# A change to a kernel

A Trainium2 kernel in Tile. Each change is traced through the code before it is run; then its result is given, and at the end why.

## The inputs

From the reference program:

~~~python
kernel_name = 'mk_adj_ffn_d1_adj_1024_ff8b70'
def setup_inputs(seed: int = 0):
    np.random.seed(seed)
    _w = jnp.asarray
    def _rec_inputs():
        import jax
        import jax.numpy as jnp
        _gk = jax.random.key(seed)
        x = -0.0002928 + 1 * jax.random.normal(jax.random.fold_in(_gk, 1), (128, 128, 1024), jnp.float32)
        _a = jax.random.bernoulli(jax.random.fold_in(_gk, 2), 0.03125, (128, 128, 128))
        adj = _a.astype(jnp.int32)
        return x, adj
    x, adj = _rec_inputs()
    def _L0_gnn_setup():
        import jax, jax.numpy as jnp
        import numpy as np
        NEG_INF = -9000000000000000.0
        ALPHA = 0.2
        H, F = (16, 64)
        key = jax.random.key(seed)
        k1, k2, k3, k4, k5 = jax.random.split(key, 5)
        B, N, D = (8, 512, 1024)
        h = jax.random.normal(k1, (B, N, D), dtype=jnp.float32)
        adj = jax.random.randint(k2, (B, N, N), 0, 2, dtype=jnp.int32)
        adj_weight = jax.random.uniform(k3, (B, N, N), dtype=jnp.float32)
        W = jax.random.normal(k4, (1, D, D), dtype=jnp.float32) * (1.414 * (6.0 / (2 * D)) ** 0.5)
        a = jax.random.normal(k5, (1, H, 2 * F, 1), dtype=jnp.float32) * 0.1
        return {'h': h, 'adj': adj, 'adj_weight': adj_weight, 'W': W, 'a': a}
    _L0_gnn_all = _L0_gnn_setup()
    _L0_gnn_in = {k: v for k, v in _L0_gnn_all.items() if k in ('W', 'a', )}
    del _L0_gnn_all
    def _L0_ffn_setup():
        import jax, jax.numpy as jnp
        import numpy as np
        B, L, H = (32, 512, 1024)
        E, R, TOP_K = (8, 16, 2)
        def _gates(cls, router_w):
            logits = jnp.einsum('bh,eh->be', cls, router_w)
            top_vals, top_idx = jax.lax.top_k(logits, TOP_K)
            mask = jnp.full_like(logits, -jnp.inf)
            rows = jnp.arange(logits.shape[0])[:, None]
            mask = mask.at[rows, top_idx].set(top_vals)
            return jax.nn.softmax(mask, axis=1)
        key = jax.random.key(seed)
        k1, k2, k3, k4 = jax.random.split(key, 4)
        x = jax.random.normal(k1, (B, L, H), dtype=jnp.float32)
        router_w = jax.random.normal(k2, (E, H), dtype=jnp.float32) * 0.02
        lora_down = jax.random.normal(k3, (E, R, H), dtype=jnp.float32) * (1.0 / np.sqrt(H))
        lora_up = jax.random.normal(k4, (E, H, R), dtype=jnp.float32) * (1.0 / np.sqrt(R))
        return {'x': x, 'router_w': router_w, 'lora_down': lora_down, 'lora_up': lora_up}
    _L0_ffn_all = _L0_ffn_setup()
    _L0_ffn_in = {k: v for k, v in _L0_ffn_all.items() if k in ('router_w', 'lora_down', 'lora_up', )}
    del _L0_ffn_all
    return {
        "x": x,
        "adj": adj,
        "L0_gnn_W": _L0_gnn_in["W"],
        "L0_gnn_a": _L0_gnn_in["a"],
        "L0_ffn_router_w": _L0_ffn_in["router_w"],
        "L0_ffn_lora_down": _L0_ffn_in["lora_down"],
        "L0_ffn_lora_up": _L0_ffn_in["lora_up"],
    }
~~~

## The kernel

This version passes the check below. Parts that the changes do not touch are left out, as marked.

~~~python
from contextlib import ExitStack
import concourse.bass as bass
import concourse.tile as tile
from concourse import mybir
from concourse.masks import make_identity
from concourse._compat import with_exitstack
F32 = mybir.dt.float32
F32R = mybir.dt.float32r
I32 = mybir.dt.int32
U32 = mybir.dt.uint32
U16 = mybir.dt.uint16
AF = mybir.ActivationFunctionType
ALU = mybir.AluOpType
AX = mybir.AxisListType
NEG_INF = -9000000000000000.0
NO_ENTRY = -3.0e38
ALPHA = 0.2
# ... lines 18 to 33 stand in the diff
    ctx: ExitStack,
    tc: tile.TileContext,
    x: bass.AP,
    x_t: bass.AP,
    adj: bass.AP,
    adj_t: bass.AP,
    w: bass.AP,
    w_t: bass.AP,
    a_t: bass.AP,
    router_c: bass.AP,
    down_t: bass.AP,
    router_t: bass.AP,
    up_t: bass.AP,
    out: bass.AP,
):
    nc = tc.nc
    B, N, D = x.shape
    P = 128
    KC = D // P
    KH = KC // 2
    F = 64
    H = D // F
    ER = up_t.shape[0]
    E = router_t.shape[1]
    R = ER // E
    TOP = 2
    GR = TOP * R
    HALF = 512
    NH = D // HALF
    HPH = HALF // F
    CPH = HALF // P
    NG, _, G, _ = adj.shape
    RP = P // G
    RD = D // RP
    QC = HALF // 2
    HPQ = QC // F
    QE = QC + HPQ
    assert N == P and ER == P and E == 8 and G == 4 and G * GR == P
    const = ctx.enter_context(tc.tile_pool(name="const", bufs=1))
    work = ctx.enter_context(tc.tile_pool(name="work", bufs=2))
    small = ctx.enter_context(tc.tile_pool(name="small", bufs=3))
    ps_w = ctx.enter_context(tc.tile_pool(name="ps_w", bufs=1, space=bass.MemoryType.PSUM))
    singles = ExitStack()
    ps_m = singles.enter_context(tc.tile_pool(name="ps_m", bufs=4, space=bass.MemoryType.PSUM))
    ctx.enter_context(tc.manual_schedule(engines={
        mybir.EngineType.PE, mybir.EngineType.DVE, mybir.EngineType.Activation,
        mybir.EngineType.Pool, mybir.EngineType.SP}))
    X, XT, MV, RSTD, WH, SC, PARTS, PH, SUMS, ATT, TT, ACC = ({} for _ in range(12))
    INNER, OTHER, DOES, HALVES = ({} for _ in range(4))
    GRP = {}
    dram = ctx.enter_context(tc.tile_pool(name="dram", bufs=1, space=bass.MemoryType.DRAM))
    table = dram.tile([E * P, KC * R], F32, name="table")
    router_table = dram.tile([P, E * KC], F32, name="router_table")
    B11, B21, B22, T1, T2, T3, NT4 = range(7)
    w_sb = const.tile([P, 7, KH, 2, QE], F32, name="w_sb")
# ... lines 89 to 100 stand in the diff
        nc.gpsimd.tensor_tensor(of["t2"], of["t3"], of["b11"], ALU.add)
        nc.gpsimd.tensor_tensor(of["nt4"], of["b21"], of["t2"], ALU.subtract)
        nc.gpsimd.tensor_tensor(of["t1"], of["b22"], of["t2"], ALU.subtract)
    def double(name):
        HALVES["left"] = None
        return ps_d.tile([P, 2, HALF], F32, tag="pd", name=name)
    def single(name):
        if ps_d is None:
            return ps_m.tile([P, HALF], F32, tag="pm", name=name)
        if HALVES["left"] is None:
            two = double(name)
            HALVES["left"] = two[:, 1]
            return two[:, 0]
        left, HALVES["left"] = HALVES["left"], None
        return left
    ps_d = None
    def in_two(t):
        return t.rearrange("p (j c) -> p j c", j=2)
    def load_x(q):
        for i in (2 * q, 2 * q + 1):
            X[i] = work.tile([P, D], F32, tag="x", name="xn", bufs=10)
            nc.sync.dma_start(X[i], x[i])
    def load_xt(q):
        XT[q] = work.tile([P, 2, KC, P], F32, tag="xt", name="xt")
        for t in range(2):
            nc.sync.dma_start(XT[q][:, t], x_t[2 * q + t])
    def load_counts(g):
        adj_i = work.tile([P, G, N], I32, tag="adj_i", name="adj_i", bufs=1)
        nc.sync.dma_start(adj_i, adj[g])
        GRP[g] = {"adj_i": adj_i}
    def load_adj(g):
        adj_f = work.tile([P, G, N], F32R, tag="adj_f", name="adj_f")
        nc.gpsimd.dma_start(adj_f, adj_t[g])
# ... lines 134 to 140 stand in the diff
    for k in range(0, KH, 2):
        nc.sync.dma_start(w_sb[:, B11, k:k + 2], w[:, 0, k:k + 2])
    nc.sync.dma_start(w_sb[:, B21], w[:, 1])
    nc.sync.dma_start(xt[:, 0, KH:KC], x_t[0, :, KH:KC])
    nc.sync.dma_start(xt[:, 1], x_t[1])
    for i, b in ((2, B22), (3, T1)):
        nc.sync.dma_start(w_sb[:, b], w[:, i])
    for i in range(2):
        X[i] = work.tile([P, D], F32, tag="x", name="xn", bufs=10)
    nc.sync.dma_start(X[0], x[0])
    wt_sb = work.tile([P, KH, D], F32, tag="y_t", name="wt_sb", bufs=1)
    wt_at = [wt_sb[:, c] for c in range(KH)]
    wt_at += [work.tile([P, D], F32, tag="x", name="wt", bufs=10) for _ in range(KH)]
    nc.sync.dma_start(wt_sb, w_t[:, 0:KH])
    for c in range(KH, KC):
        nc.sync.dma_start(wt_at[c], w_t[:, c])
    nc.sync.dma_start(X[1], x[1])
# ... lines 158 to 164 stand in the diff
        nc.sync.dma_start(router_k, router_c)
        nc.sync.dma_start(down_sb, down_t)
    mean_of, sum_of = (work.tile([P, P], F32, tag="dn", name=n) for n in ("mean_of", "sum_of"))
    nc.vector.memset(mean_of, 1.0 / D)
    nc.vector.memset(sum_of, 1.0 / 32)
    def stay_busy(n, of):
        idle = single("idle")[:, 0:P]
        for _ in range(n):
            nc.tensor.matmul(idle, of, of, start=True, stop=True)
    stay_busy(9, mean_of)
    ident = const.tile([P, P], F32, name="ident")
# ... lines 176 to 182 stand in the diff
    of_graph = const.tile([P, G], F32, name="of_graph")
    nc.vector.tensor_reduce(of_graph, ident.rearrange("p (g r) -> p g r", g=G), AX.X, ALU.add)
    slot = const.tile([P, G * TOP], F32, name="slot")
    nc.vector.tensor_reduce(slot, ident.rearrange("p (j r) -> p j r", r=R), AX.X, ALU.add)
    order = const.tile([P, E], F32, name="order")
    for e in range(E):
        nc.vector.memset(order[:, e:e + 1], float(E - e))
    own_order = const.tile([P, 1], F32, name="own_order")
    at_slot = small.tile([P, G * TOP], F32, tag="own", name="at_slot", bufs=2)
    nc.vector.tensor_tensor(at_slot, slot, order, ALU.mult)
    nc.vector.tensor_reduce(own_order, at_slot, AX.X, ALU.add)
    a_two = work.tile([P, KC, 32], F32, tag="up", name="a_two", bufs=1)
    w_mean, ROWS = [], []
    def place_a():
        nc.vector.memset(a_two, 0.0)
        for half in range(2):
            for f in range(2):
                rows, chunks = slice(f * F, (f + 1) * F), slice(half * KH, (half + 1) * KH)
                nc.vector.tensor_tensor(a_two[rows, chunks, 2 * half + f],
                                        a_cols[rows, 0, chunks], a_cols[rows, 1, chunks], ALU.add)
    def fourths(*parts):
        sizes = [rows[0].free_size() for rows in parts]
        pc = single("pc")[:, 0:sum(sizes)]
        at = 0
        for rows, n in zip(parts, sizes):
            for u in range(2):
                for c in range(KH):
                    nc.tensor.matmul(pc[c * 32:(c + 1) * 32, at:at + n], mean_of[:, 0:32],
                                     rows[u * KH + c], start=(u == 0), stop=(u == 1),
                                     tile_position=(0, c * 32))
            at += n
        part = work.tile([P, HALF], F32, tag="hp", name="part")[:, 0:at]
        nc.scalar.copy(part, pc)
        return part
    def partial_means(h):
        return fourths([w_at(h, k)[:, :, MAIN] for k in range(KC)])
    def column_means(part):
        pc = single("w_mean")
        nc.tensor.matmul(pc, sum_of, part, start=True, stop=True)
        w_mean.append(in_two(pc))
    def center_block(h, b):
        part = w_sb[:, b, :, :, MAIN]
        nc.vector.tensor_tensor(part, part, w_mean[h][:, None].to_broadcast(part.shape),
                                ALU.subtract)
    def score_rows(n, half):
        if half == 0:
            ROWS.append(single("rows"))
        for t in range(KH):
            c = half * KH + t
# ... lines 232 to 234 left out
    def center_rows():
# ... lines 236 to 241 left out
        nc.vector.tensor_scalar(less, less, -1.0 / D, None, op0=ALU.mult)
        turned = work.tile([P, NH, HALF], F32, tag="tt", name="score_rows")
# ... lines 244 to 246 left out
    def turn_rows(turned):
        for u in range(2):
            pt = single("cols").rearrange("p (k n) -> p k n", k=KH)
            for k in range(KH):
                nc.tensor.transpose(pt[:, k], turned[:, u, k * P:(k + 1) * P], ident)
            for half in range(2):
                nc.scalar.copy(
                    a_two[:, u * KH:(u + 1) * KH, half * HPH:(half + 1) * HPH].rearrange(
                        "p k (t f) -> p k t f", f=2),
                    pt.rearrange("p k (t r) -> p k t r", t=KH)[:, :, :, 2 * half:2 * half + 2])
    def score_columns():
        def own(u, h):
            return a_two[:, u * KH:(u + 1) * KH, h * HPH:(h + 1) * HPH].rearrange(
                "p k (j c) -> p k j c", j=2)
        of = {b: w_sb[:, b, :, :, SCORES] for b in range(7)}
        b11, b21, b22, b12 = own(0, 0), own(1, 0), own(1, 1), own(0, 1)
        nc.gpsimd.tensor_copy(of[B11], b11)
        nc.gpsimd.tensor_tensor(of[T3], b22, b12, ALU.subtract)
        nc.gpsimd.tensor_tensor(of[T2], of[T3], b11, ALU.add)
        nc.gpsimd.tensor_copy(of[B21], b21)
        nc.gpsimd.tensor_tensor(of[T1], b22, of[T2], ALU.subtract)
        nc.gpsimd.tensor_copy(of[B22], b22)
        nc.gpsimd.tensor_tensor(of[NT4], b21, of[T2], ALU.subtract)
    def first_scores():
        ps = single("ps")[:, 0:2 * P]
        for u in range(2):
            for c in range(KH):
                k = u * KH + c
                nc.tensor.matmul(ps[c * 32:(c + 1) * 32], a_two[:, k], xt[:, :, k],
                                 start=(u == 0), stop=(u == 1), tile_position=(0, c * 32))
        part = work.tile([P, 2, P], F32, tag="hp", name="part")
        nc.scalar.copy(part, ps.rearrange("p (t n) -> p t n", t=2))
        return part
    def turn_scores(part):
        ps = single("ps")
        for t in range(2):
            nc.tensor.matmul(ps[:, t * H:(t + 1) * H], part[:, t], fold, start=True, stop=True)
        SC[0] = small.tile([P, 2, H], F32, tag="sc0", name="sc0", bufs=1)
        nc.scalar.copy(SC[0], ps[:, 0:2 * H].rearrange("p (t h) -> p t h", t=2))
    def table_parts():
        return fourths([down_sb.rearrange("p e r k -> p k (e r)")[:, k] for k in range(KC)])
# ... lines 288 to 292 left out
    def experts(part, sums):
        nonlocal down_row, up_row
        pr = single("pr")
        nc.tensor.matmul(pr[:, 0:ER], sum_of, part, start=True, stop=True)
# ... lines 297 to 300 left out
        nc.vector.scalar_tensor_tensor(
            router_k, pr[:, ER:ER + E, None].to_broadcast([P, E, KC]), -1.0 / G, router_k,
            op0=ALU.mult, op1=ALU.add)
        nc.sync.dma_start(router_table, router_k.rearrange("p e k -> p (e k)"))
        down = down_sb.rearrange("p e r k -> p (e r) k")
        nc.vector.tensor_tensor(down, down, pr[:, 0:ER, None].to_broadcast([P, ER, KC]),
# ... lines 307 to 309 left out
        rows = work.tile([P, P], I32, tag="hp", name="rows")
        nc.gpsimd.iota(rows, pattern=[[0, G * TOP], [1, R]], base=E * R, channel_multiplier=0)
        at_r = work.tile([P, P], F32, tag="hp", name="at_r")
        nc.vector.tensor_tensor(at_r, rows, ident, ALU.mult)
        up_row = const.tile([P, 1], F32, name="up_row")
# ... lines 315 to 317 left out
        down_row = const.tile([P, 1], F32, name="down_row")
# ... lines 319 to 324 left out
    def rstd_of(dst, var):
        nc.gpsimd.tensor_scalar(dst, var, EPS, None, op0=ALU.add)
        nc.gpsimd.tensor_tensor(dst, dst, half_pow.to_broadcast([P, 2]), ALU.pow)
# ... lines 328 to 332 left out
    def first_rstd(q):
        RSTD[q] = small.tile([P, 2], F32, tag="rstd", name="rstd")
        rstd_of(RSTD[q], MV.pop(q)[:, :, 1])
    def sums_of(i):
# ... lines 337 to 345 left out
        nc.gpsimd.tensor_scalar(mv[:, 3:4], mv[:, 2:3], -1.0 / D, None, op0=ALU.mult)
    def less():
        got = small.tile([P, 3], F32, tag="less", name="less", bufs=1)
        nc.gpsimd.tensor_scalar(got, MV[0][:, 0, 0:3], -1.0, None, op0=ALU.mult)
        return got
    def squares_of(q):
        for t in range(2):
            mv = MV[q][:, t]
            nc.scalar.activation(scratch, X[2 * q + t], AF.Square, bias=mv[:, 3:4],
                                 accum_out=mv[:, 4:5])
        RSTD[q] = small.tile([P, 2], F32, tag="rstd", name="rstd")
        nc.gpsimd.tensor_scalar(RSTD[q], MV.pop(q)[:, :, 4], 1.0 / D, EPS, op0=ALU.mult,
                                op1=ALU.add)
        nc.gpsimd.tensor_tensor(RSTD[q], RSTD[q], half_pow.to_broadcast([P, 2]), ALU.pow)
    def pair_sums(q, only=None):
        xt = XT[q]
        a11, a12 = xt[:, 0, 0:KH], xt[:, 0, KH:KC]
        a21, a22 = xt[:, 1, 0:KH], xt[:, 1, KH:KC]
        if only in (None, 0):
            s1, s2, s4 = (work.tile([P, KH, P], F32, tag=n, name=n, bufs=b)
                          for n, b in (("s1", 2), ("s2", 1), ("s4", 2)))
            SUMS[q] = s1, s2, a21 if q else first_s3, s4
        s1, s2, s3, s4 = SUMS[q]
        for n, task in enumerate(((s1, a21, a22, ALU.add), (s2, s1, a11, ALU.subtract),
# ... lines 370 to 382 stand in the diff
        st = GRP[g]
        nz = work.tile([P, G, N], F32, tag="hp", name="nz")
        nc.vector.tensor_scalar(nz, st["adj_i"], 0.0, None, op0=ALU.not_equal)
        n = st["n"] = small.tile([P, 2, G], F32, tag="n", name="n")
        nc.vector.tensor_reduce(n[:, 0], nz, AX.X, ALU.add)
    def no_entries(g):
        st = GRP[g]
        n = st["n"]
        nc.gpsimd.tensor_scalar(n[:, 1], n[:, 0], -1.0, float(N), op0=ALU.mult, op1=ALU.add)
        full = small.tile([P, G], F32, tag="full", name="full")
        nc.gpsimd.tensor_scalar(full, n[:, 1], 0.0, NO_ENTRY, op0=ALU.is_equal, op1=ALU.mult)
        neg = small.tile([P, G], F32, tag="negv", name="negv")
        nc.gpsimd.tensor_scalar(neg, full, NEG_INF, None, op0=ALU.min)
        st["neg"] = neg
    def slot_of(n):
        return ps_w.tile([P, 2, HALF], F32, tag=f"pw{n}", name=f"pw{n}")
    def pair(q):
        cols = slice(0, QE) if q else MAIN
        first = q % 2
        slots = {"x": first, "y": 1 - first, "z": first} if q else {"x": 0, "z": 1, "y": 0}
        banks, started, tiles = {}, set(), {}
        s1, s2, s3, s4 = (lambda n=n: SUMS[q][n] for n in range(4))
        of = {"M1": ("x", lambda: XT[q][:, 0, 0:KH], B11), "M2": ("x", lambda: XT[q][:, 0, KH:KC], B21),
              "M6": ("y", s2, T2), "M5": ("y", s1, T1), "M3": ("y", s4, B22), "M7": ("z", s3, T3),
              "M4": ("z", lambda: XT[q][:, 1, KH:KC], NT4)}
        def c(b):
            if "wh" not in tiles:
                tiles["wh"] = WH[q] = work.tile([P, 3, 2, QE], F32, tag="wh", name="wh", bufs=1)
# ... lines 411 to 417 stand in the diff
            if name not in banks:
                banks[name] = slot_of(slots[name])
            fresh = (name, j) not in started
            for k in range(KH) if only is None else (only,):
                nc.tensor.matmul(banks[name][:, j, cols], lhs()[:, k, :], w_sb[:, rhs, k, j, cols],
                                 start=(fresh and k == 0), stop=(k == KH - 1),
                                 skip_group_check=not fresh)
            if only in (None, KH - 1):
                started.add((name, j))
        def read(dst, name, plus):
            nc.vector.tensor_tensor(dst[:, :, cols], banks[name][:, :, cols], plus[:, :, cols],
                                    ALU.add)
        def copy_p1():
            WH["p1"] = c(0)
            nc.scalar.copy(c(0)[:, :, cols], banks["x"][:, :, cols])
        def high_0():
            WH[q, 0] = banks["x"]
            PARTS[q] = work.tile([P, 2, 2 * NH, HALF], F32R, tag="parts", name="parts", bufs=1)
            high(q, 0)
# ... lines 437 to 469 stand in the diff
            return at["zy"][:, "zy".index(name), 0:QE]
        def part(name, lhs, rhs, fresh):
            for k in range(KI):
                nc.tensor.matmul(bank(name), sums(lhs)[:, k], w_of[rhs][:, k],
                                 start=(fresh and k == 0), stop=(k == KI - 1),
                                 skip_group_check=not fresh)
        def keep_first():
            at["p1"] = work.tile([P, QE], F32, tag="ip1", name="ip1", bufs=1)
            nc.scalar.copy(at["p1"], bank("x"))
# ... lines 479 to 500 stand in the diff
        def do(*names):
            for n in names:
                f, *args = does[n]
                f(*args)
        if q:
            for names in (("M1", "p1"), ("M6", "u2"), ("M2", "hi0", "sc0"), ("M5", "u4"),
                          ("M7", "c22"), ("M3", "c12"), ("M4", "c21")):
                do(names[0] + "a", names[0] + "b", *names[1:])
                yield
            return
        PARTS[q] = work.tile([P, 2, 2 * NH, HALF], F32R, tag="parts", name="parts", bufs=1)
        for n, then, half_way in (
                ("M1", ("p1",), None), ("M2", (), keep("", column_means, "part 0")),
                ("M7", (), keep("", column_means, "part 1")), ("M6", ("u2",), None),
                ("M5", ("u4", "c22"), None), ("M3", ("c12",), None),
                ("M4", ("c21",), keep("scores", first_scores))):
            for k in range(KH):
                if half_way and k == KI:
                    half_way[0]()
                for j in range(2):
# ... lines 521 to 536 left out
    def attention_weights(q):
        g, first = divmod(2 * q, G)
        st = GRP[g]
        shape = [P, 2, H]
# ... lines 541 to 545 left out
        sc = SC.pop(q)
        for dst, raw in (((blocks[:, 1:], WH[q][:, :, :, SCORES]), (blocks[:, 0], sc)) if q
                         else ((e, sc),)):
            nc.vector.scalar_tensor_tensor(dst, raw, ALPHA, raw, op0=ALU.mult, op1=ALU.max)
# ... lines 550 to 552 left out
        p = small.tile([P, 2, 2, H], F32, tag="p", name="p", bufs=2)
# ... lines 554 to 558 left out
    def divide_weights(q):
        g, first = divmod(2 * q, G)
        st = GRP[g]
        shape = [P, 2, H]
        pair = slice(first, first + 2)
        p = ATT[q]
        z = small.tile([P, 2, 2, H], F32, tag="z", name="z", bufs=2)
        nc.vector.tensor_mul(z, p, st["n"][:, :, pair, None].to_broadcast(z.shape))
        den = small.tile(shape, F32, tag="den", name="den", bufs=2)
        nc.vector.scalar_tensor_tensor(den, z[:, 0], TINY, z[:, 1], op0=ALU.add, op1=ALU.add)
        nc.vector.reciprocal(den, den)
        ATT[q] = small.tile(shape, F32, tag="att", name="att")
        nc.vector.tensor_mul(ATT[q], p[:, 0], den)
# ... lines 572 to 579 left out
    def weigh_sum(i):
        ph = PH[i].rearrange("p j (h f) -> p (j h) f", f=F)
        nc.vector.tensor_tensor(ph, ph, ATT[i // 2][:, i % 2, :, None].to_broadcast([P, H, F]),
# ... lines 583 to 595 left out
    def less_mean(i):
        acc = ACC[i // 2][:, i % 2]
        nc.gpsimd.tensor_scalar(acc[:, 1:2], acc[:, 0:1], -1.0 / D, None, op0=ALU.mult)
    def squares(i):
        acc = ACC[i // 2][:, i % 2]
        nc.scalar.activation(whole(i), X[i], AF.Square, bias=acc[:, 1:2], accum_out=acc[:, 2:3])
        PH.pop(i)
    def update(i):
        for f in (weigh_sum, add_above, exp_sum, add_below, less_mean):
            f(i)
# ... lines 606 to 609 left out
    def second_stats(q):
# ... lines 611 to 615 left out
        acc = ACC.pop(q)
        rstd, mul, off = (st[n][:, t:t + 2] for n in ("rstd", "mul", "off"))
        nc.gpsimd.tensor_scalar(rstd, acc[:, :, 2], 1.0 / D, EPS, op0=ALU.mult, op1=ALU.add)
# ... lines 619 to 624 left out
    def y_of(i):
        g, t = divmod(i, G)
        if "y_t" not in GRP[g]:
            GRP[g]["y_t"] = work.tile([P, KC, G * P], F32, tag="y_t", name="y_t", bufs=1)
        return GRP[g]["y_t"][:, :, t * P:(t + 1) * P]
    def turn(i):
        halves = work.tile([P, 2, D], U16, tag="hp", name="halves")
        nc.scalar.copy(halves, X[i].bitcast(U16).rearrange("p (d s) -> p s d", s=2))
        TT[i] = work.tile([P, 2 * KC, P], U16, tag="tt", name="tt")
        nc.sync.dma_start(TT[i], halves.rearrange("p s d -> p (s d)"), transpose=True)
    def rejoin(i):
        nc.scalar.copy(y_of(i).bitcast(U16).rearrange("p k (n s) -> p s k n", s=2),
                       TT.pop(i).rearrange("p (s k) n -> p s k n", s=2))
# ... lines 638 to 644 left out
    def keep_turned(i):
        y = y_of(i)
        for h, pt in enumerate(TT.pop(i)):
# ... lines 648 to 653 left out
    def first_row(i):
        g, t = divmod(i, G)
        if "rows" not in GRP[g]:
            GRP[g]["rows"] = dram.tile([G, D], F32, tag="rows", name="rows", bufs=2)
# ... lines 658 to 665 left out
            st["add"] = small.tile([P, G * E + G], F32, tag="add", name="add", bufs=1)
        nc.gpsimd.tensor_scalar(st["add"][:, G * E:], st["rstd"], ident[:, 0:1], None,
                                op0=ALU.mult)
    def row_parts(g):
        st = GRP[g]
        prod = work.tile([P, E, RD], F32, tag="hp", name="prod")
        nc.vector.tensor_tensor(prod, router_sb, st["row"][:, None].to_broadcast([P, E, RD]),
                                ALU.mult)
        part = small.tile([P, E], F32, tag="part", name="part", bufs=1)
        if "add" not in st:
            st["add"] = small.tile([P, G * E + G], F32, tag="add", name="add", bufs=1)
        nc.vector.tensor_reduce(part, prod, AX.X, ALU.add)
        nc.vector.tensor_tensor(st["add"][:, 0:G * E].rearrange("p (g e) -> p g e", g=G),
                                of_graph[:, :, None].to_broadcast([P, G, E]),
                                part[:, None].to_broadcast([P, G, E]), ALU.mult)
    def turned_parts(g, last):
# ... lines 682 to 684 left out
            st["add"] = small.tile([P, G * E + G], F32, tag="add", name="add", bufs=1)
        add = st["add"][:, 0:G * E].rearrange("p (g e) -> p g e", g=G)[:, G - 1:G] if last else (
            st["add"][:, 0:(G - 1) * E].rearrange("p (g e) -> p g e", e=E))
        shape = [P, n, E, KC]
        prod = work.tile(shape, F32, tag="hp", name="prod")
# ... lines 690 to 693 left out
        else:
            pieces = [(st["y_t"].rearrange("p k (g n) -> p g n k", g=G)[:, 0:n, 0:1],
                       slice(0, KC))]
        for rows, k in pieces:
            part = prod[:, :, :, k]
            nc.vector.tensor_tensor(part, rows.to_broadcast(part.shape),
                                    router[:, :, :, k].to_broadcast(part.shape), ALU.mult)
        nc.vector.tensor_reduce(add, prod, AX.X, ALU.add)
    def logits(g):
# ... lines 703 to 710 left out
        st["dev"] = single("dev")[:, 0:G]
        nc.tensor.matmul(st["dev"], ones, st["add"][:, G * E:], start=True, stop=True)
        down_dense(g, 2, 2, range(5, KC))
    def choose(g, half=None):
# ... lines 715 to 725 left out
        for s in range(TOP) if half is None else (half,):
# ... lines 727 to 734 left out
        if half != 0:
# ... lines 736 to 738 left out
            st.update(val=val, pr=pr)
# ... lines 740 to 757 left out
    def fetch_rows(g):
# ... lines 759 to 766 left out
        st["at"] = at_down, at_up
    def fetch(g, j):
        st = GRP[g]
        at_down, at_up = st["at"]
        if j < G * TOP:
            if "down" not in st:
                st["down"] = work.tile([P, G * TOP * R, KC], F32, tag="down", name="down", bufs=1)
# ... lines 774 to 777 left out
        st["up"] = work.tile([P, D], F32, tag="up", name="up", bufs=1)
# ... lines 779 to 781 left out
    def ffn_down(g):
        st = GRP[g]
        pd = double("pd")[:, 0]
        for k in range(KC):
            for t in range(G):
                nc.tensor.matmul(pd[t * GR:(t + 1) * GR, 0:P],
                                 st["down"][:, t * GR:(t + 1) * GR, k],
                                 st["y_t"][:, k, t * P:(t + 1) * P],
                                 start=(k == 0), stop=(k == KC - 1),
                                 tile_position=(0, t * GR))
        st["pd"] = pd[:, 0:P]
    def gate_down(g):
        st = GRP[g]
        st["dn"] = work.tile([P, P], F32, tag="dn", name="dn")
        nc.scalar.mul(st["dn"], st.pop("pd"), st["gate"])
    def ffn_up(g, h):
        st = GRP[g]
        cols = slice(h * HALF, (h + 1) * HALF)
        pu = st["pu", h] = [single("pu") for _ in range(G)]
        for t in range(G):
            rows = slice(t * GR, (t + 1) * GR)
            nc.tensor.matmul(pu[t], st["dn"][rows], st["up"][rows, cols], start=True, stop=True,
                             tile_position=(t * GR, 0))
    def add_up(g, h, two):
        st = GRP[g]
        cols = slice(h * HALF, (h + 1) * HALF)
        for t in (2 * two, 2 * two + 1):
# ... lines 809 to 811 left out
            if h:
                nc.sync.dma_start(out[g * G + t], X.pop(g * G + t))
    block = [w_sb[:, b].rearrange("p k j c -> p (k j c)") for b in (B11, B21)]
    up_all = block[0][:, 0:D]
    down_of_rows = block[0][:, D:2 * D].rearrange("p (e r k) -> p e r k", e=E, r=R)
    down_all = block[1][:, 0:D].rearrange("p (k e r) -> p k e r", e=E, r=R)
    router_all = block[1][:, D:D + E * KC]
# ... lines 819 to 826 left out
    def down_dense(g, t, n, chunks=range(8)):
        st = GRP[g]
        if "pd" not in st:
            st["pd"] = slot_of(0)[:, 0]
        cols = slice(t * P, (t + n) * P)
        for k in chunks:
            nc.tensor.matmul(st["pd"][:, cols], down_all[:, k].rearrange("p e r -> p (e r)"),
                             st["y_t"][:, k, cols], start=(k == 0), stop=(k == KC - 1))
    def gates_dense(g):
# ... lines 836 to 842 left out
        st["dn"] = work.tile([P, G, P], F32, tag="s1", name="dn_all", bufs=2)
        pd = st["pd"].rearrange("p (t n) -> p t n", t=G)
        for t in (slice(0, 1), slice(1, G)):
            nc.vector.tensor_tensor(st["dn"][:, t], pd[:, t],
                                    gate[:, t, None].to_broadcast(pd[:, t].shape), ALU.mult)
    def up_dense(g):
        st = GRP[g]
        for t in range(G):
            y = X.pop(g * G + t)
            for h in range(NH):
                cols = slice(h * HALF, (h + 1) * HALF)
                pu = single("pu")
                nc.tensor.matmul(pu, st["dn"][:, t], up_all[:, cols], start=True, stop=True)
# ... lines 856 to 858 left out
    def combine(dst, x, y, op):
        nc.vector.tensor_tensor(w_sb[:, dst, :, :, MAIN], w_sb[:, x, :, :, MAIN],
                                w_sb[:, y, :, :, MAIN], op)
    def keep_c11():
        bank = WH[0, 0]
        WH[0, 0] = work.tile([P, 2, QC], F32, tag="hp", name="c11")
        nc.scalar.copy(WH[0, 0], bank[:, :, MAIN])
    def correct(less, halves):
        c, by = (WH[0, 0], less[:, 2:3]) if halves == 2 else (WH["p1"][:, :, MAIN], less[:, 0:1])
        nc.vector.scalar_tensor_tensor(c, w_mean[0], by, c, op0=ALU.mult, op1=ALU.add)
    got = {}
    def keep(name, f, *of):
        def task():
            got[name] = f(*(got.get(o, o) for o in of))
        return (task,)
    def prepare(gaps):
        gaps[0] += [(place_a,), (pair_sums, 0)]
        gaps[1] += [keep("part 0", partial_means, 0)]
        gaps[2] += [(keep_c11,), keep("part 1", partial_means, 1),
                    (center_block, 0, B11), (combine, T3, B22, T1, ALU.subtract),
                    (combine, T2, T3, B11, ALU.add)]
        gaps[3] += [(center_block, 1, B22), (combine, T1, B22, T2, ALU.subtract),
# ... lines 881 to 890 left out
    def tasks(q):
        g, part = divmod(q - 2, 2)
        i = 2 * q - 2
        more = q + 1 < NQ
        does = pair(q)[0]
        p = q - 1
        does.update({
            "aw": (attention_weights, p), "pe": (exp_weights, p), "aw2": (divide_weights, p),
            "ss": (second_stats, p)})
        for t in range(2):
            y = i + t
            does.update({
                f"A{t}": (attend, y), f"h{t}": (weigh_sum, y), f"x{t}": (add_above, y),
                f"e{t}": (exp_sum, y), f"y{t}": (add_below, y), f"n{t}": (less_mean, y),
                f"q{t}": (squares, y), f"t{t}": (turn, y), f"rj{t}": (rejoin, y),
                f"jn{t}": (join, y), f"ro{t}": (first_row, y) if y < B - G else None,
                f"st{t}": (first_stats, 2 * q + 2 + t) if more else None})
        does["rs"] = (first_rstd, q + 1) if more else None
        for n in range(4):
            does[f"ps{n}"] = (pair_sums, q + 1, n) if more else None
        does.update({"lx": (load_x, q + 1) if more else None, "lt": (load_xt, q + 1) if more else None})
        if part:
            does.update({
                "wg": (weigh, g), "D": (ffn_down, g), "dn": (gate_down, g),
                "U0": (ffn_up, g, 0), "U1": (ffn_up, g, 1),
                "ac": (group_adj, g + 2) if g + 2 < NG else None,
                "an": (no_entries, g + 2) if g + 2 < NG else None,
                "lc": (load_counts, g + 3) if g + 3 < NG else None})
            for h in range(2):
                for two in range(2):
                    does[f"v{h}{two}"] = (add_up, g, h, two)
        else:
            does.update({
                "sr": (spread_rows, g), "rp": (row_parts, g), "L": (logits, g),
# ... lines 925 to 932 stand in the diff
    def do(q, name):
        if name.endswith("-"):
            q, name = q - 1, name[:-1]
        if DOES[q][name]:
            f, *args = DOES[q][name]
            f(*args)
    def between(q):
        DOES[q] = tasks(q)
        for name in (EVEN, ODD)[q % 2]:
            if q > 2 or not name.endswith("-"):
                do(q, name)
        if q == NQ - 1:
            load_all()
            load_router()
            order_all()
    def at_the_ends(q):
        gaps = [[] for _ in range(8)]
        if q == 0:
            prepare(gaps)
        g, part = divmod(q - 2, 2)
        ffn = 0 <= g < NG
        if ffn and not part:
            gaps[6] += [(logits, g), (choose, g)]
        if q < NQ:
            gaps[6] += [(high, q, 3), (high, q, 1)]
            gaps[7].append((high, q, 2))
        if ffn and not part:
            gaps[6] += [(ratio, g), (weigh, g)]
        if 0 < q <= NQ:
# ... lines 962 to 964 left out
            else:
                gaps[0].append((weights, q - 1))
            gaps[1] += [(attend, i), (update, i)]
            gaps[2].append((attend, i + 1))
            if q < NQ:
                gaps[2] += [(turn, i), (update, i + 1), (squares, i)]
                gaps[3] += [(turn, i + 1), (squares, i + 1)]
                gaps[4] += [(second_stats, q - 1), (rejoin, i)]
                gaps[5].append((rejoin, i + 1))
            else:
                gaps[2] += [(squares, i), (update, i + 1), (turn_at_end, i),
# ... lines 976 to 980 left out
            if i < B - G:
                gaps[1].append((first_row, i))
                gaps[2].append((first_row, i + 1))
        if q + 1 < NQ:
            if q:
                gaps[3].append((first_stats, 2 * q + 2))
            gaps[4 if q else 5].append((pair_sums, q + 1))
            if q:
                gaps[4] += [(first_stats, 2 * q + 3), (first_rstd, q + 1)]
        if q == NQ:
            gaps[2].insert(1, (down_dense, NG - 1, 0, 2, range(0, 4)))
            gaps[3][0:0] = [(down_dense, NG - 1, 0, 2, range(4, 8)), (stay_busy, 2, ident)]
        if ffn and part:
            gaps[0] += [(gates_dense, g), (up_dense, g)]
        if q < 2:
            gaps[5] += [(group_adj, q), (no_entries, q), (load_counts, q + 1)]
        if q == 0:
            gaps[5].append((load_adj, 1))
        if q < NQ:
            if q:
                gaps[3].insert(0, (low, q, 0))
            gaps[6 if q else 7] += [(low, q, 3), (low, q, 1)]
            if q:
                gaps[7].append((low, q, 2))
        if q == 0:
            gaps[7] += [(sums_of, 2), (sums_of, 3)]
        if q == 1:
# ... lines 1008 to 1013 stand in the diff
            between(q)
            continue
        if q == 1:
            singles.close()
            ps_d = ctx.enter_context(tc.tile_pool(name="ps_d", bufs=2, space=bass.MemoryType.PSUM))
            HALVES["left"] = None
        if q == NQ:
            for name in (EVEN, ODD)[q % 2]:
                if name.endswith("-"):
                    do(q, name)
        gaps = at_the_ends(q)
        if q + 1 < NQ:
            load_xt(q + 1)
            load_x(q + 1)
        products = project(q) if q < NQ else iter(())
        for gap in gaps:
            for f, *args in gap:
                f(*args)
            next(products, None)
def kernel(x, adj, L0_gnn_W, L0_gnn_a, L0_ffn_router_w, L0_ffn_lora_down, L0_ffn_lora_up):
# ... lines 1034 to 1039 left out
    down, up = np.asarray(L0_ffn_lora_down), np.asarray(L0_ffn_lora_up)
    E, R, D = down.shape
    B, N, _ = x.shape
    P, G = 128, 4
    W = W.reshape(D, D)
    a = a.reshape(a.shape[1], 2, -1).transpose(1, 0, 2).reshape(2, D)
    blocks = W.reshape(2, D // P // 2, P, 2, 2, D // 4)
    w_l = np.zeros((P, 4, D // P // 2, 2, D // 4 + 4), W.dtype)
    for b, (u, h) in enumerate(((0, 0), (1, 0), (1, 1), (0, 1))):
        w_l[:, b, :, :, :D // 4] = blocks[u, :, :, h].transpose(1, 0, 2, 3)
    laid = {
        "x": x,
        "x_t": x.reshape(B, N, D // P, P).transpose(0, 3, 2, 1),
        "adj": adj.reshape(B // G, G, N, N).transpose(0, 2, 1, 3),
        "adj_t": adj.reshape(B // G, G, N, N).transpose(0, 3, 1, 2),
        "w": w_l,
        "w_t": W.T.reshape(D // P, P, D).transpose(1, 0, 2),
        "a_t": a.reshape(2, D // P, P).transpose(2, 0, 1),
        "router_c": router.reshape(E, D // P, P).transpose(2, 0, 1),
        "down_t": down.reshape(E, R, D // P, P).transpose(3, 0, 1, 2),
        "router_t": np.tile(router.reshape(E, P // G, -1).transpose(1, 0, 2), (G, 1, 1)),
# ... lines 1061 to 1067 stand in the diff
        arrays[f"in_{name}"] = v
        args.append(nc.dram_tensor(f"in_{name}", v.shape, mybir.dt.from_np(v.dtype),
                                   kind="ExternalInput").ap())
    args.append(nc.dram_tensor("out_y", x.shape, F32, kind="ExternalOutput").ap())
    with tile.TileContext(nc) as tc:
        adj_ffn_kernel(tc, *args)
    r = run_bass_kernel_spmd(nc, [arrays], core_ids=[0])
    return r.results[0]["out_y"]
~~~

## The check

Each version is built for the chip and then run in the instruction-level simulator with its race detector on. The run must end, and the outputs must be finite and agree with the reference within bounds. A version can fail by a data race, a semaphore race, a deadlock, NaN or inf, wrong values, a read of memory that it has not written, or a refusal by the build. The simulator fills memory that was never written with NaN and refuses most reads of bytes that still belong to an earlier tile. Tile gives a tile its slot at its first write; tiles of one tag take their slots in the order in which the code first writes them, while other ready work may be reordered; a deadlock over slots is found when the kernel is built. The race detector takes semaphore waits and drains, with what follows from them, as order. Queue order serves between TensorE's matmuls and transposes, except in the row-tile case below; on another engine it does not order a compute instruction's write after an earlier compute instruction's read, whatever the distance. It also counts as data races, when nothing orders them, two engines on one PSUM bank and 32-partition quadrant, reads included; two matmuls from different row tiles of one tiling mode into one bank and quadrant; and two Pool instructions in which different Q7 cores both read or both write the same 16 partitions, the cores being counted from each operand's start partition. A wait on an engine's compute instruction covers its earlier compute instructions. Most reads of SBUF or PSUM bytes last written under another tensor's name are refused, padding included.

## Change 1, to the kernel above

~~~diff
--- before.py
+++ after.py
@@ -18,16 +18,17 @@
 EPS = 1e-5
 TINY = 1e-30
 EVEN = """
-lo0- e1- M5b- wg- M5a- M7a- y1- ac- M7b- u4- c22- ps0- ro1- c12- n0- q0- t0- D- M4b- t1-
-st0- n1- ps1- dn- st1- q1- an- U0- M1b v00- ss- v01- rj0- M4a- U1- c21- ro0- v10- aw hi3-
-hi1- M1a ps3- v11- rs- hi2- lo1- lo3- M6a lc- rj1- jn0- lo2- p1 A0 jn1- lt pe ps2- M6b A1 u2
+lo0- e1- eo- wg- M7a- y1- ac- M7b- u4- c22- ps0- ro1- f- n0- q0- t0- D- M4b- t1- st0- n1- ps1- dn-
+st1- q1- an- U0- M1b v00- ss- v01- rj0- M4a- U1- c21- ro0- v10- aw hi3- hi1- M1a ps3- v11- rs-
+hi2- lo1- lo3- M6a lc- rj1- jn0- lo2- p1 A0 jn1- lt pe ps2- M6b A1 u2
 """.split()
 ODD = """
-aw2- M2b- M2a- M5b- h0- hi0- ps0- ps1- x0- sc0- ps3- lx- h1- M5a- lo0- is0- M7a- x1- e0- y0-
-e1- u4- is2- ro0- M7b- y1- n0- c22- q0- is1- ro1- sr- is3- st0- n1- I7- I6- t0- ps2- I1- ip-
-q1- M4a- ipa- st1- r- ss- I5- rp- I4- s- M4b- c21- rs- L- hi2- I3- ch0- d1- lo2- hi3- I2-
-ch1- t1- fr- M6a d0- aw rj0- M1b M1a hi1- la- pe lo1- aw2 lo3- M6b A0 jn0- h0 lx p1 jn1- u2
-A1 x0 rj1- fe0- fe1- fe2- fe3- fe4- fe5- fe6- fe7- fe8- h1 M2b x1 lt e0 M2a f hi0 sc0 ra- y0
+aw2- M2b- M2a- ps0- Jt0- ps1- Jt1- h0- hi0- Jt2- x0- sc0- lo0- J6- Jt3- h1- J1- Jp- Ja- J7- x1- J2-
+Jd- Jr- e0- y0- e1- J5- lx- J4- Js- J3- Je- ps3- It0- y1- It1- M7a- ro0- M7b- n0- c22- q0- It2-
+ro1- sr- It3- st0- n1- I7- I6- t0- ps2- I1- Ip- q1- M4a- Ia- st1- Ir- ss- I5- rp- I4- Is- M4b-
+c21- rs- L- hi2- I3- ch0- Ie- lo2- hi3- I2- ch1- t1- fr- M6a Id- aw rj0- M1b M1a hi1- la- pe lo1-
+aw2 lo3- M6b A0 jn0- h0 lx p1 jn1- u2 A1 x0 rj1- fe0- fe1- fe2- fe3- fe4- fe5- fe6- fe7- fe8- h1
+M2b x1 lt e0 M2a hi0 sc0 ra- y0
 """.split()
 @with_exitstack
 def adj_ffn_kernel(
@@ -89,12 +90,12 @@
     BLOCK = [[B11, B21], [T1, B22]]
     MAIN, SCORES = slice(0, QC), slice(QC, QE)
     KI = KH // 2
-    w_in = const.tile([P, 3, KI, QE], F32, name="w_in")
+    w_in = {b: const.tile([P, 3, KI, QE], F32, name=f"w_in{b}") for b in (T1, B22)}
     def inner(b):
         quarter = [[w_sb[:, b, u * KI:(u + 1) * KI, j] for j in range(2)] for u in range(2)]
         (b11, b12), (b21, b22) = quarter
         return {"b11": b11, "b21": b21, "b22": b22, "t1": b12,
-                "t3": w_in[:, 0], "t2": w_in[:, 1], "nt4": w_in[:, 2]}
+                "t3": w_in[b][:, 0], "t2": w_in[b][:, 1], "nt4": w_in[b][:, 2]}
     def inner_blocks(b):
         of = inner(b)
         nc.gpsimd.tensor_tensor(of["t3"], of["b22"], of["t1"], ALU.subtract)
@@ -134,7 +135,7 @@
         GRP[g]["adj_f"] = adj_f
     def w_at(h, k):
         return w_sb[:, BLOCK[h][k // KH], k % KH]
-    a_cols = small.tile([P, 2, KC], F32, tag="a_cols", name="a_cols", bufs=1)
+    a_cols = small.tile([P, 2, KC], F32, tag="m", name="a_cols", bufs=2)
     nc.scalar.dma_start(a_cols, a_t)
     xt = XT[0] = work.tile([P, 2, KC, P], F32, tag="xt", name="xt")
     nc.sync.dma_start(xt[:, 0, 0:KH], x_t[0, :, 0:KH])
@@ -158,7 +159,7 @@
     first_s3 = work.tile([P, 2, KH, P], F32, tag="x", name="first_s3", bufs=10)[:, 0]
     scratch = work.tile([P, D], F32, tag="x", name="scratch", bufs=10)
     router_sb = const.tile([P, E, RD], F32, name="router_sb")
-    router_k = small.tile([P, E, KC], F32, tag="router_k", name="router_k", bufs=1)
+    router_k = small.tile([P, E, KC], F32, tag="p", name="router_k", bufs=2)
     down_sb = work.tile([P, G * TOP, R, KC], F32, tag="down", name="down_sb", bufs=1)
     def load_experts():
         nc.sync.dma_start(router_sb, router_t)
@@ -176,7 +177,7 @@
     make_identity(nc, ident)
     half_pow = const.tile([P, 1], F32, name="half_pow")
     nc.vector.memset(half_pow, -0.5)
-    fold = small.tile([P, H], F32, tag="fold", name="fold", bufs=1)
+    fold = small.tile([P, H], F32, tag="den", name="fold", bufs=2)
     nc.vector.tensor_reduce(fold, ident.rearrange("p (t h) -> p h t", t=KH)[:, 0:H], AX.X, ALU.add)
     ones = const.tile([P, P], F32, name="ones")
     nc.vector.memset(ones, 1.0)
@@ -370,13 +371,14 @@
                                   (s3, a11, a21, ALU.subtract), (s4, a12, s2, ALU.subtract))):
             if only in (None, n):
                 nc.gpsimd.tensor_tensor(*task)
-    def inner_sums(q, only):
-        of_a, of_b = SUMS[q][3], SUMS[q + 1][3]
+    def inner_sums(q, b, only):
+        of_a, of_b = (SUMS[p][3 if b == B22 else 0] for p in (q, q + 1))
         a11, a12 = of_a[:, 0:KI], of_a[:, KI:KH]
         a21, a22 = of_b[:, 0:KI], of_b[:, KI:KH]
         if only == 0:
-            INNER[q] = [work.tile([P, KI, P], F32, tag=n, name=n, bufs=1) for n in ("i1", "i2", "i4")]
-        i1, i2, i4 = INNER[q][0:3]
+            INNER[q, b] = [work.tile([P, KI, P], F32, tag=n, name=n, bufs=1)
+                           for n in ("i1", "i2", "i4")]
+        i1, i2, i4 = INNER[q, b]
         nc.gpsimd.tensor_tensor(*((i1, a21, a22, ALU.add), (i2, i1, a11, ALU.subtract),
                                   (a21, a11, a21, ALU.subtract), (i4, a12, i2, ALU.subtract))[only])
     def group_adj(g):
@@ -411,7 +413,7 @@
             return tiles["wh"][:, b]
         def u4():
             if "u4" not in tiles:
-                tiles["u4"] = work.tile([P, 2, QE], F32, tag="u4", name="u4", bufs=1)
+                tiles["u4"] = work.tile([P, 2, QE], F32, tag="u4", name="u4", bufs=2)
             return tiles["u4"]
         def half(n, j, only=None):
             name, lhs, rhs = of[n]
@@ -437,33 +439,46 @@
         def scores_0():
             SC[q] = small.tile([P, 2, HPQ], F32, tag="sc", name="sc")
             nc.scalar.copy(SC[q], banks["x"][:, :, SCORES])
-        def add_other():
-            nc.gpsimd.tensor_tensor(OTHER[q], OTHER[q], c(0), ALU.add)
+        def add_first():
+            nc.gpsimd.tensor_tensor(OTHER[q, T1], OTHER[q, T1], c(0), ALU.add)
+        def add_third():
+            nc.gpsimd.tensor_tensor(c(0), OTHER[q, T1], OTHER[q, B22], ALU.add)
+        def of_first():
+            return OTHER[q, T1]
         does = {f"{n}{'ab'[j]}": (half, n, j) for n in of for j in range(2)}
         does.update({
             "p1": (copy_p1,), "hi0": (high_0,), "sc0": (scores_0,),
             "u2": (lambda: read(c(1), "y", c(0)),), "u4": (lambda: read(u4(), "y", c(0)),),
             "c22": (lambda: read(c(2), "z", u4()),), "c21": (lambda: read(c(1), "z", c(1)),),
-            "c12": (lambda: read(c(0), "y", OTHER.pop(q, c(0))),), "f": (add_other,)})
+            "c12": (lambda: read(c(0), "y", c(0)),)})
         for b in range(4):
             does[f"lo{b}"] = (low, q, b)
             if b:
                 does[f"hi{b}"] = (high, q, b)
+        if q > 1:
+            for n in ("M5a", "M5b", "M3a", "M3b", "c12"):
+                del does[n]
         if q > 1 and q % 2 == 0:
-            does.update(joint(q, u4, lambda: c(0)))
+            del does["u4"]
+            does.update(joint(q, T1, "J", lambda: c(1), u4))
+            does.update(joint(q, B22, "I", u4, lambda: c(0)))
+        elif q > 1:
+            does.update({
+                "eo": (add_first,), "u4": (lambda: read(of_first(), "y", of_first()),),
+                "f": (add_third,), "c22": (lambda: read(c(2), "z", of_first()),)})
         return does, banks, half
-    def joint(q, plus, dst):
-        w_of = inner(B22)
+    def joint(q, b, letter, plus, dst):
+        w_of, of = inner(b), 3 if b == B22 else 0
         at = {}
         def sums(name):
             if name in ("i1", "i2", "i4"):
-                return INNER[q][("i1", "i2", "i4").index(name)]
-            of = SUMS[q + (name in ("i3", "a22"))][3]
-            return of[:, 0:KI] if name in ("a11", "i3") else of[:, KI:KH]
+                return INNER[q, b][("i1", "i2", "i4").index(name)]
+            a = SUMS[q + (name in ("i3", "a22"))][of]
+            return a[:, 0:KI] if name in ("a11", "i3") else a[:, KI:KH]
         def bank(name):
             if name == "x":
                 if name not in at:
-                    at["x"] = single("ix")[:, 0:QE]
+                    at["x"] = (single("ix") if b == B22 else slot_of(0)[:, 0])[:, 0:QE]
                 return at["x"]
             if "zy" not in at:
                 at["zy"] = slot_of(1)
@@ -479,22 +494,25 @@
         def add_first():
             nc.gpsimd.tensor_tensor(dst()[:, 1], plus()[:, 1], at["p1"], ALU.add)
         def to_other():
-            other = OTHER[q + 1] = work.tile([P, 2, QE], F32, tag="other", name="other", bufs=1)
+            tag, bufs = ("other", 1) if b == B22 else ("u4", 2)
+            other = OTHER[q + 1, b] = work.tile([P, 2, QE], F32, tag=tag, name="other", bufs=bufs)
             nc.vector.tensor_tensor(other[:, ::-1], at["zy"][:, :, 0:QE],
                                     at["p1"][:, None].to_broadcast([P, 2, QE]), ALU.add)
         def in_other():
-            other = OTHER[q + 1]
+            other = OTHER[q + 1, b]
             nc.vector.tensor_tensor(other, at["zy"][:, :, 0:QE], other, ALU.add)
         def first_half():
             nc.vector.tensor_tensor(dst()[:, 0], bank("x"), plus()[:, 0], ALU.add)
         def second_half():
             nc.vector.tensor_tensor(dst()[:, 1], bank("y"), dst()[:, 1], ALU.add)
-        return {
-            "I1": (part, "x", "a11", "b11", True), "I6": (part, "y", "i2", "t2", True),
-            "I7": (part, "z", "i3", "t3", True), "I2": (part, "x", "a12", "b21", False),
-            "I5": (part, "y", "i1", "t1", False), "I4": (part, "z", "a22", "nt4", False),
-            "I3": (part, "y", "i4", "b22", False), "ip": (keep_first,), "ipa": (add_first,),
-            "r": (to_other,), "s": (in_other,), "d0": (first_half,), "d1": (second_half,)}
+        does = {
+            "1": (part, "x", "a11", "b11", True), "6": (part, "y", "i2", "t2", True),
+            "7": (part, "z", "i3", "t3", True), "2": (part, "x", "a12", "b21", False),
+            "5": (part, "y", "i1", "t1", False), "4": (part, "z", "a22", "nt4", False),
+            "3": (part, "y", "i4", "b22", False), "p": (keep_first,), "a": (add_first,),
+            "r": (to_other,), "s": (in_other,), "d": (first_half,), "e": (second_half,)}
+        does.update({f"t{n}": (inner_sums, q, b, n) for n in range(4)})
+        return {letter + n: task for n, task in does.items()}
     def project(q):
         does, banks, half = pair(q)
         DOES[q] = does
@@ -925,8 +943,6 @@
                 "ch0": (choose, g, 0), "ch1": (choose, g, 1), "fr": (fetch_rows, g),
                 "ra": (ratio, g),
                 "la": (load_adj, q // 2 + 1) if q // 2 + 1 < NG else None})
-            for n in range(4):
-                does[f"is{n}"] = (inner_sums, q, n)
             for n in range(G * TOP + 1):
                 does[f"fe{n}"] = (fetch, g, n)
         return does
@@ -1008,6 +1024,7 @@
             gaps[0].append((squares_of, 1))
             gaps[5] += [keep("tables", table_parts), keep("router", router_sums)]
             gaps[7] += [keep("", experts, "tables", "router"), (inner_blocks, B22)]
+            gaps[5].append((inner_blocks, T1))
         return gaps
     for q in range(NQ + 2):
         if 1 < q < NQ:
@@ -1061,7 +1078,7 @@
         "up_t": up.transpose(0, 2, 1).reshape(E * R, D),
     }
     nc = bacc.Bacc("TRN2", target_bir_lowering=False, num_devices=1,
-                   dynamic_dma_scratch_size=4096)
+                   dynamic_dma_scratch_size=2048)
     arrays, args = {}, []
     for name, v in laid.items():
         v = np.ascontiguousarray(v)
~~~

### Trace

1. The diff, hunk by hunk.
- `EVEN`/`ODD`: new task orders. `M5a/M5b` and `is*` go; `eo-`, `f-`, `J*` and `It*` come in; `ip`, `ipa`, `r`, `s`, `d0`, `d1` become `Ip`, `Ia`, `Ir`, `Is`, `Id`, `Ie`.
- `w_in`: two const tiles, for T1 and B22, each [128,3,2,260] fp32.
- `a_cols` moves to tag "m", `router_k` to tag "p", `fold` to tag "den", all bufs=2.
- `inner_sums(q, b, only)`: uses s1 for T1, s4 for B22; tags i1/i2/i4 bufs=1.
- `u4`: bufs=2.
- `pair`: `add_first`, `add_third`; odd `u4` and `c22` read `OTHER[q, T1]`.
- `joint`: bank x is `slot_of(0)` for T1; `other` for T1 takes tag "u4".
- `inner_blocks(T1)` added to q=1 gaps[5].
- DMA scratch 4096 to 2048.

2. Which pair do the names serve? `between(q)` runs `(EVEN, ODD)[q % 2]`, and "-" means q-1. In `ODD` at q=3 the "-" names belong to pair 2 (even, has J and I). In `EVEN` at q=4 they belong to pair 3 (`eo`, `f`). NQ is 64 (B=128), so the last pair 63 finishes in the q==NQ loop over `EVEN`. No deleted key (`M5`, `M3`, `c12`, even `u4`) remains in either list.

3. Algebra, even pair. M5 = s1·T1 is shared by pairs q and q+1, since T1 is the same matrix. For pair 2: `u2` gives c(1)=U2. `Ja` writes u4[:,1] = c(1)[:,1] + p1; `Jd` writes u4[:,0] = x + c(1)[:,0], with x = I1+I2 after `J1`, `J2`; `Je` adds y = I6+I5+I3. So u4 = U2+M5, as before. `Jp` precedes `J2`; `Jr` precedes `J5`; `Js` follows `J4` and precedes `J3`. `to_other` writes other[1]=z+p1, other[0]=y+p1; `in_other` adds z (I7+I4) to 0 and y (I6+I5) to 1. other[0]=P1+P6+P7+P4 (nt4 negated), other[1]=P7+P1+P6+P5: C21 and C22. `c22` and `Ia`/`Id` read u4 afterwards; `c21` rewrites c(1) after `Ja`, `Jd` read it.

4. Algebra, odd pair 3. `eo`: OTHER[T1] += c(0)=P1. `u4`: += y, which holds only M6 now, giving U4. `c22` = z(M7) + U4. `f`: c(0) = U4 + OTHER[B22] = C12. `hi0` and `sc0` read bank x, not c(0), and `p1`, `u2` precede `eo`. `M4b-` follows `c22-`. The values agree.

5. In-place `(a21, a11, a21, subtract)` on s1 of pair q+1. `ps0-` writes s1(3); `Jt0-` reads it; `ps1-` computes s2 = s1 − a11; then `Jt2-` overwrites s1(3)[:, 0:2]. `ps1-` stands before `Jt2-`, and M5 of pair 3 is deleted, so no later reader wants the old s1. `ps3-` (s4) precedes `It0-`. `ps2` for pair 3 comes later but only `M7` of pair 3 needs it.

6. Tag s1, bufs=2. s1(2) is written at q=1, s1(3) in `ODD` at q=3; s1(4) at `ps0-` in `EVEN` q=4 needs s1(2) released, last read by `J2-` earlier. s1(5) in `ODD` q=5 needs s1(3), last read at `J4-` q=3. s4 follows the old pattern. `dn_all` at the end finds s1(62) done.

7. Tags i1/i2/i4, bufs=1. `It0-` writes new i1 after `J5-`, `It1-` new i2 after `J6-`, `It3-` new i4 after `J3-`. Each earlier reader is already issued.

8. Tag u4, bufs=2. Pair 0 and 1 each take a u4 tile. In `ODD` q=3: u4(2) at `Ja`, other(3,T1) at `Jr`: two live. At q=5 u4(4) needs u4(2), last read by `Id-` at q=3; other(5) needs other(3), last read by `f-` at q=4. No cycle.

9. PSUM slots, even pair q=2: x→pw0, y→pw1, z→pw0. `J6-` takes pw1 after `u2` (end of `EVEN`) read M6. `J1-` takes pw0 after `hi0-`, `sc0-`; `high` is left out, so whether `lo0-` reads the bank is unseen, but `lo0-` also precedes `J1-`. `M7a-` takes pw0 after `Jd-`. `I7-` takes pw1 after `Je-`. `M6a` of pair 3 has y→pw0, after `c21-`; `M1b` has x→pw1, after `Ie-`. All in order. `J2` with start=False adds onto J1's bits in pw0 bank 0; no other start touches that bank. z and y sit in separate banks of pw1. `Jp` on ScalarE and `J2` share one tile, which Tile orders.

10. `inner_blocks(T1)` at q=1 gaps[5]: reads w_sb[T1], final after q=0 preparation including `score_columns`. Its third line is `of["t1"] = b22 − t2`, writing w_sb[:, T1, 0:2, 1] in place. Does M5 of pair 1 still read it? `project(1)` advances after each gap: M1 after gap 0, M6 after 1, M2 after 2, M5 after 3, M7 after 4, M3 after 5. M5 is issued before gap 5, so the write follows its last read. B22's own rewrite in gap 7 follows M3. `w_at` readers are all at q=0.

11. Retagged small tiles. `fold` on "den": written at setup, read in `turn_scores` at q=0; the first `den` comes at q=1 and two slots exist. `router_k` on "p": its load (`load_experts`) is placed in left-out lines, and its last read is `experts` at q=1 gap 7. p(0) is made at q=1 gap 0 and takes the second slot; p(1) comes at q=2, after `experts`. Sizes: p is 2·2·16·4 = 256 bytes, `router_k` 8·8·4 = 256. `a_cols` on "m": the other tiles of tag "m" are in left-out lines; `a_cols` is done after `place_a` in q=0 gap 0.

12. Space. Growth: w_in 3·2·260·4 = 6240 bytes, u4 slot 2080; savings 2048 scratch plus 64+256+64. Net about 5.9 KiB per partition. The total cannot be formed, since several tiles are left out. The Trainium skill, Debugging Trainium Hangs, says too many descriptors for the carveout on the Pool queue hang a DMA; `adj_f` uses the Pool queue with a cast, and `fetch` is left out. How many descriptors fit in 2048 bytes, the Trainium skill does not say.

13. Pool neighbours. `Jt0`–`Jt3`, `eo`, `f`, `Ja` all start at partition 0 over 128 partitions, in SBUF only, so each core keeps its own partitions. PSUM reads are on VectorE with one PSUM input each.

14. Weighing. The algebra, slot orders and first writes hold on the printed lines. The riskiest new access is the in-place rewrite of w_sb[T1] by `inner_blocks`, closed by its place in gaps[5] after `("M5", "u4")` is issued following gap 3. Space and the smaller scratch remain open but unshown. A pass is forecast.

Verdict before the run: it passes the check (chance of passing: 66 in 100).

### Result

The version passed the check.

## Why change 1 passed

A near version deadlocked:

~~~text
DeadlockException: Deadlock detected!
Tile w_in_78 (needed by I-621, InstTensorTensor from kernel.py::101) is waiting for a slot of tag 'w_in' (without tag= or offset=, a tile's tag is its name) of pool 'const' (bufs=1); all of that tag's slots are held by w_in_77.
If the tiles on a line above must be live at the same time, raise bufs= for their tag or give some of them another tag.
  line 1089, in kernel: with tile.TileContext(nc) as tc:
~~~

From that version to this one:

~~~diff
--- before.py
+++ after.py
@@ -91,5 +91,5 @@
     MAIN, SCORES = slice(0, QC), slice(QC, QE)
     KI = KH // 2
-    w_in = {b: const.tile([P, 3, KI, QE], F32, name="w_in") for b in (T1, B22)}
+    w_in = {b: const.tile([P, 3, KI, QE], F32, name=f"w_in{b}") for b in (T1, B22)}
     def inner(b):
         quarter = [[w_sb[:, b, u * KI:(u + 1) * KI, j] for j in range(2)] for u in range(2)]
~~~

The easiest break was in pool `const`, bufs=1, which now holds two `w_in` tiles at once. The message states the deciding rule: without `tag=` or `offset=`, a tile's tag is its name, and that tag has one slot.

`name=f"w_in{b}"` gives T1 and B22 a tag and a slot each. The near version wrote `name="w_in"` for both. There w_in_77 is likely the T1 tile, first written by `inner_blocks(T1)` in gaps[5] at q=1. w_in_78 is likely the B22 tile, and I-621 likely the `of["t3"]` subtract of `inner_blocks(B22)` in gaps[7].

The T1 tile cannot be released early. `J6` of pair 4 still reads `w_in[b][:, 1]`, together with an i2 tile written by `Jt1`. Tag "i2" has bufs=1, so `Jt1` of pair 4 waits for `I6` of pair 2 to finish with the earlier i2. `I6` reads the B22 tile, which has no slot until the T1 tile goes. That closes the cycle.

The kernel before change 1 also used `name="w_in"`, but for a single tile, so one slot sufficed.

The trace in hindsight. The forecast was right, carried by the algebra and slot orders of steps 3 to 10. The risk the near version shows was missed: step 1 listed "two const tiles", and no step tested their tags against bufs=1.

Step 10 is false in "Its third line": the `of["t1"]` write is the fourth and last instruction of `inner_blocks`, after t3, t2 and nt4; its place in gaps[5] is what matters, and that holds. Step 12 is false in "about 5.9 KiB": 6240 + 2080 − 2048 − 384 is 5888 bytes, which is 5.75 KiB.

Step 13 is false in "PSUM reads are on VectorE": `Jp` and `Ip` read PSUM on ScalarE, `nc.scalar.copy(at["p1"], bank("x"))`.

Step 2 (NQ), step 9 (`high`, `low`), step 10 (the place of `score_columns`, all readers of `w_at`) and step 11 (tag "m", `load_experts`, p(0)) rested on left-out lines. The pass settles the space doubt of step 12. It settles the 2048 scratch for the build and simulator only; on the chip that is not run.

To carry over. When a change turns one tile of a bufs=1 pool into several built in a loop or comprehension, check whether they are live together; if so, raise `bufs=` for their tag or give each its own name or tag, since the name serves as the tag when neither `tag=` nor `offset=` is given.
